# A change to a kernel

A Trainium2 kernel in raw Bass. Each change is traced through the code before it is run; then its result is given, and at the end why.

## The inputs

From the reference program:

~~~python
kernel_name = 'mk_adj_resnorm_d1_adj_r2_06c082'
_drawn_inputs = setup_inputs
def setup_inputs(seed: int=0):
    np.random.seed(seed)
    _w = jnp.asarray
    def _rec_inputs():
        import jax
        import jax.numpy as jnp
        _gk = jax.random.key(seed)
        x = -0.0002928 + 1 * jax.random.normal(jax.random.fold_in(_gk, 1), (8, 2048, 128), jnp.float32)
        _a = jax.random.bernoulli(jax.random.fold_in(_gk, 2), 0.0078125, (8, 2048, 2048))
        _a = jnp.logical_or(_a, jnp.eye(2048, dtype=bool))
        _af = _a.astype(jnp.float32)
        _af = _af * jax.random.uniform(jax.random.fold_in(_gk, 3), (8, 2048, 2048), jnp.float32, 0.05, 1)
        adj = _af
        return (x, adj)
    x, adj = _rec_inputs()
    def _L0_gnn_setup():
        import jax, jax.numpy as jnp
        import numpy as np
        ALPHA = 0.2
        MLP_ALPHA = 0.01
        EPS = 1e-05
        def leaky(x, a):
            return jnp.where(x >= 0, x, a * x)
        key = jax.random.key(seed)
        ks = jax.random.split(key, 12)
        B, N, FIN, FOUT, K = (4, 2048, 128, 128, 64)
        s = 0.05
        return {'h': jax.random.normal(ks[0], (B, N, FIN), jnp.float32), 'adj': jax.random.uniform(ks[1], (B, N, N), jnp.float32), 'W': jax.random.normal(ks[2], (FIN, FOUT), jnp.float32) * s, 'a': jax.random.normal(ks[3], (FOUT, 1), jnp.float32) * s, 'ln_g': jnp.ones((FOUT,), jnp.float32), 'ln_b': jnp.zeros((FOUT,), jnp.float32), 'W1': jax.random.normal(ks[4], (FOUT, FOUT), jnp.float32) * s, 'b1': jnp.zeros((FOUT,), jnp.float32), 'W2': jax.random.normal(ks[5], (FOUT, FOUT), jnp.float32) * s, 'b2': jnp.zeros((FOUT,), jnp.float32), 'W3': jax.random.normal(ks[6], (FOUT, FOUT), jnp.float32) * s, 'b3': jnp.zeros((FOUT,), jnp.float32), 'k': K}
    _L0_gnn_all = _L0_gnn_setup()
    _L0_gnn_in = {k: v for k, v in _L0_gnn_all.items() if k in ('W', 'a', 'ln_g', 'ln_b', 'W1', 'b1', 'W2', 'b2', 'W3', 'b3')}
    del _L0_gnn_all
    return {'x': x, 'adj': adj, 'L0_gnn_W': _L0_gnn_in['W'], 'L0_gnn_a': _L0_gnn_in['a'], 'L0_gnn_ln_g': _L0_gnn_in['ln_g'], 'L0_gnn_ln_b': _L0_gnn_in['ln_b'], 'L0_gnn_W1': _L0_gnn_in['W1'], 'L0_gnn_b1': _L0_gnn_in['b1'], 'L0_gnn_W2': _L0_gnn_in['W2'], 'L0_gnn_b2': _L0_gnn_in['b2'], 'L0_gnn_W3': _L0_gnn_in['W3'], 'L0_gnn_b3': _L0_gnn_in['b3']}
def setup_inputs(seed=0):
    import zlib
    import numpy as np
    out = dict(_drawn_inputs(seed))
    spreads = {'L0_gnn_ln_g': (1.0, 0.2),
     'L0_gnn_ln_b': (0.0, 0.1),
     'L0_gnn_b1': (0.0, 0.1),
     'L0_gnn_b2': (0.0, 0.1),
     'L0_gnn_b3': (0.0, 0.1)}
    factors = {'adj': 6.205, 'L0_gnn_a': 5.857}
    for name, (base, spread) in spreads.items():
        noise = np.random.default_rng([zlib.crc32(name.encode()), seed]).standard_normal(out[name].shape)
        drawn = base * np.exp(spread * noise) if base else spread * noise
        out[name] = jnp.asarray(drawn.astype(out[name].dtype))
    for name, factor in factors.items():
        out[name] = (out[name] * factor).astype(out[name].dtype)
    return out
~~~

## The kernel

This version passes the check below.

~~~python
import concourse.bass as bass
from concourse import mybir
from contextlib import ExitStack
B, N, F, BLK = 8, 2048, 128, 64
P = 128
TG = 4
ROWS = TG * P
GROUPS = B * N // ROWS
GPB = N // ROWS
BG = ROWS // BLK
EPS = 1e-5
SLOPE_E, SLOPE = 0.2, 0.01
FIRST, LAST = -3, GROUPS + 3
LOOP_FROM, LOOP_TO = 5, 29
class Group:
    def __init__(self, i, k):
        self.i, self.k = i, k
    def __add__(self, d):
        return Group(self.i, self.k + d)
    def __sub__(self, d):
        return Group(self.i, self.k - d)
    def real(self):
        return not isinstance(self.i, int) or 0 <= 4 * self.i + self.k < GROUPS
    def ring(self, size):
        return self.k % size
    def batch(self):
        return self.i + self.k // GPB
    def done(self, per=1):
        return self.i * (4 * per) + (self.k + 1) * per
    def dma_done(self, dmas=1):
        return (self.i + self.k // 4 + 1) * (16 * dmas)
def wait(eng, sem, group, per=1):
    if isinstance(group.i, int) and group.done(per) <= 0:
        return
    eng.wait_ge(sem, group.done(per))
def slots(eng, slot, late=0, before=None):
    for n in range(FIRST, LOOP_FROM - late):
        if before and n in before:
            before[n]()
        slot(Group(0, n))
    with eng.Fori(LOOP_FROM // 4, LOOP_TO // 4) as i:
        for k in range(4):
            slot(Group(i, LOOP_FROM % 4 + k - late))
    for n in range(LOOP_TO - late, LAST + 1):
        slot(Group(0, n))
def program(nc, x, adj, W, a, ln_g, ln_b, W1, b1, W2, b2, W3, b3, out):
    f32, bf16 = mybir.dt.float32, mybir.dt.bfloat16
    ALU, ACT, AX = mybir.AluOpType, mybir.ActivationFunctionType, mybir.AxisListType
    ctx = ExitStack()
    with ctx:
        def sb(name, shape, dt=f32):
            return ctx.enter_context(nc.sbuf_tensor(name, shape, dt))
        def ps(name, shape, dt=f32):
            return ctx.enter_context(nc.psum_tensor(name, shape, dt))
        def sem(name):
            return ctx.enter_context(nc.semaphore(name))
        W_sb, W1_sb, W2_sb, W3_sb = (sb(f"{n}_sb", [P, F]) for n in ("W", "W1", "W2", "W3"))
        a_sb, b1_sb, b2_sb = (sb(f"{n}_sb", [P, 1]) for n in ("a", "b1", "b2"))
        g_bc, b_bc, b3_bc = (sb(f"{n}_bc", [P, F]) for n in ("g", "b", "b3"))
        WT = sb("WT", [P, F])
        WW1 = sb("WW1", [P, F])
        W2T, W23 = sb("W2T", [P, F]), sb("W23", [P, F])
        wa_bc = sb("wa_bc", [P, F])
        a_wide = sb("a_wide", [P, P])
        Wc, W3c, b3c = sb("Wc", [P, F]), sb("W3c", [P, F]), sb("b3c", [P, F])
        wmean = sb("wmean", [P, 3])
        ident = sb("ident", [P, P])
        ones_f = sb("ones_f", [P, P])
        ones = sb("ones", [P, P], bf16)
        b3_hi, b3_mid, b3_lo = (sb(f"b3_{n}", [P, F], bf16) for n in ("hi", "mid", "lo"))
        b3_rest, b3_rest2 = sb("b3_rest", [P, F]), sb("b3_rest2", [P, F])
        b3_rows = sb("b3_rows", [P, TG, F], bf16)
        b3_sel = sb("b3_sel", [P, F])
        b3_sel2, b3_sel3, b3_all = sb("b3_sel2", [P, F]), sb("b3_sel3", [P, F]), sb("b3_all", [P, F])
        eps = sb("eps", [P, 1])
        xt = [sb(f"x{i}", [P, TG, F]) for i in range(4)]
        at = [sb(f"adj{i}", [P, TG, BLK]) for i in range(4)]
        xw = [sb(f"xw{i}", [P, TG, F]) for i in range(2)]
        e_x = [sb(f"e_x{i}", [P, TG]) for i in range(2)]
        e_lk = [sb(f"e_lk{i}", [P, TG]) for i in range(2)]
        score = [sb(f"score{i}", [P, TG, BLK]) for i in range(2)]
        smax = [sb(f"smax{i}", [P, TG]) for i in range(2)]
        prob = [sb(f"prob{i}", [P, TG, BLK]) for i in range(2)]
        psum_ = [sb(f"probsum{i}", [P, TG]) for i in range(2)]
        pinv = [sb(f"probinv{i}", [P, TG]) for i in range(2)]
        pT = [sb(f"pT{i}", [P, TG, 2, BLK]) for i in range(2)]
        sx = [sb(f"sx{i}", [P, ROWS]) for i in range(2)]
        y1 = [sb(f"y1_{i}", [P, ROWS]) for i in range(2)]
        y2 = [sb(f"y2_{i}", [P, ROWS]) for i in range(2)]
        up1 = [sb(f"up1_{i}", [P, ROWS]) for i in range(2)]
        b1_up, b2_up = sb("b1_up", [P, 1]), sb("b2_up", [P, 1])
        b1_s, b2_s, b2_all, b2_wide = sb("b1_s", [P, 1]), sb("b2_s", [P, 1]), sb("b2_all", [P, 1]), sb("b2_wide", [P, P])
        junk = sb("junk", [P, 2, TG, F])
        ssq = [sb(f"ssq{i}", [P, TG]) for i in range(2)]
        u = [sb(f"u{i}", [P, TG, F]) for i in range(4)]
        t1 = [sb(f"t{i}", [P, TG, F]) for i in range(2)]
        r = [sb(f"r{i}", [P, TG, F]) for i in range(2)]
        stats = sb("stats", [P, 2, TG, 6])
        mv = [sb(f"mv{i}", [P, TG, 2]) for i in range(2)]
        o = [sb(f"o{i}", [P, TG, F]) for i in range(4)]
        small = lambda n: [[sb(f"{n}{j}{i}", [P, TG]) for i in range(2)] for j in range(2)]
        var, lnv, y0, y0sq, corr, rstd = (small(n) for n in ("var", "lnv", "y0_", "y0sq", "corr", "rstd"))
        nmr = [sb(f"nmr{i}", [P, TG]) for i in range(2)]
        pt_ps = ps("pt_ps", [P, 512])
        sx_ps, y1_ps, y2_ps = ps("sx_ps", [P, 512]), ps("y1_ps", [P, 512]), ps("y2_ps", [P, 512])
        z_ps = [ps(f"z_ps{i}", [P, TG, F]) for i in range(4)]
        wa_loaded = sem("wa_loaded")
        w_loaded = sem("w_loaded")
        const_made = sem("const_made")
        W_turned, W2_turned = sem("W_turned"), sem("W2_turned")
        wa_done, ww1_done = sem("wa_done"), sem("ww1_done")
        b1w2_done, b2w3_done = sem("b1w2_done"), sem("b2w3_done")
        a_wide_made, WT_made, W2T_made = sem("a_wide_made"), sem("WT_made"), sem("W2T_made")
        wa_made = sem("wa_made")
        Wc_made, W3c_made, b1_made, ww1_made = sem("Wc_made"), sem("W3c_made"), sem("b1_made"), sem("ww1_made")
        b2_made, b3_made = sem("b2_made"), sem("b3_made")
        step = sem("step")
        x_loaded = [sem(f"x_loaded{i}") for i in range(4)]
        adj_loaded = [sem(f"adj_loaded{i}") for i in range(4)]
        stored = [sem(f"stored{i}") for i in range(4)]
        xw_made = sem("xw_made")
        e_summed = sem("e_summed")
        e_made = sem("e_made")
        scaled = sem("scaled")
        max_made = sem("max_made")
        shifted = sem("shifted")
        exp_made = sem("exp_made")
        sum_made = sem("sum_made")
        inv_made = sem("inv_made")
        prob_made = sem("prob_made")
        transposed = sem("transposed")
        pT_made = sem("pT_made")
        sx_done = sem("sx_done")
        sx_made = sem("sx_made")
        l1_done = sem("l1_done")
        up1_made = sem("up1_made")
        y1_made = sem("y1_made")
        l2_done = sem("l2_done")
        y2_made = sem("y2_made")
        z_done = sem("z_done")
        ssq_made = sem("ssq_made")
        u_made = sem("u_made")
        t_made = sem("t_made")
        r_made = sem("r_made")
        stats_made = sem("stats_made")
        mv_made = sem("mv_made")
        var_made, ln_made, y0_made, sq_made, corr_made, rstd_made = (
            [sem(f"{n}{j}") for j in range(2)]
            for n in ("var_made", "ln_made", "y0_made", "sq_made", "corr_made", "rstd_made"))
        nmr_made = sem("nmr_made")
        o_made = sem("o_made")
        x_flat = x.rearrange("b n f -> (b n) f")
        out_flat = out.rearrange("b n f -> (b n) f")
        def rows_of(flat, g):
            return bass.AP(tensor=flat.tensor, offset=g.i * (4 * ROWS * F) + g.k * (ROWS * F),
                           ap=[[F, P], [P * F, TG], [1, F]])
        def blocks_of(g, t):
            step = BLK * (N + 1)
            return bass.AP(tensor=adj.tensor, offset=g.batch() * (N * N) + ((g.k % GPB) * BG + t) * step,
                           ap=[[N, BLK], [2 * step, TG], [1, BLK]])
        def wide(v):
            return v[:, :].rearrange("p (s o) -> p s o", o=1).broadcast_to([P, TG, BLK])
        def each_tile(v):
            return v[:, :].rearrange("p (o f) -> p o f", o=1).broadcast_to([P, TG, F])
        block = ctx.enter_context(nc.Block())
        @block.sync
        def _(sync):
            def load(g):
                if not g.real():
                    return
                wait(sync, sx_done, g - 4)
                wait(sync, u_made, g - 4)
                sync.dma_start(xt[g.ring(4)][:, :, :], rows_of(x_flat, g)).then_inc(x_loaded[g.ring(4)], 16)
                wait(sync, scaled, g - 4)
                for t in range(2):
                    sync.dma_start(at[g.ring(4)][BLK * t:BLK * t + BLK, :, :],
                                   blocks_of(g, t)).then_inc(adj_loaded[g.ring(4)], 16)
            def slot(n):
                load(n + 4)
                g = n - 4
                if g.real():
                    wait(sync, o_made, g)
                    sync.dma_start(rows_of(out_flat, g), o[g.ring(4)][:, :, :]).then_inc(stored[g.ring(4)], 16)
            for dst, src in ((W_sb, W), (a_sb, a)):
                sync.dma_start(dst[:, :], src[:, :]).then_inc(wa_loaded, 16)
            load(Group(0, 0))
            column = lambda v: v.rearrange("(p o) -> p o", o=1)
            everywhere = lambda v: v.rearrange("(o f) -> o f", o=1).broadcast_to([P, F])
            for dst, src in ((W3_sb, W3), (b3_bc, everywhere(b3)), (b1_sb, column(b1)), (W1_sb, W1), (W2_sb, W2),
                             (b_bc, everywhere(ln_b)), (b2_sb, column(b2)), (g_bc, everywhere(ln_g))):
                sync.dma_start(dst[:, :], src[:, :]).then_inc(w_loaded, 16)
            slots(sync, slot, late=1)
            for k in range(4):
                sync.wait_ge(stored[k], 16 * (GROUPS // 4))
        @block.gpsimd
        def _(pool):
            pool.memset(ident[:, :], 0.0).then_inc(const_made, 1)
            pool.memset(ones_f[:, :], 1.0).then_inc(const_made, 1)
            pool.wait_ge(const_made, 1)
            pool.affine_select(out=ident[:, :], in_=ident[:, :], compare_op=ALU.not_equal, fill=1.0,
                               base=0, pattern=[[-1, P]], channel_multiplier=1).then_inc(const_made, 1)
            pool.memset(ones[:, :], 1.0).then_inc(const_made, 1)
            pool.memset(eps[:, :], EPS).then_inc(const_made, 1)
            pool.memset(b3_rows[:, :, :], 0.0).then_inc(const_made, 1)
            for i in range(2):
                pool.memset(pT[i][:, :, :, :], 0.0).then_inc(const_made, 1)
            pool.wait_ge(wa_made, 1)
            def slot(n):
                g = n - 4
                if g.real():
                    wait(pool, r_made, g)
                    if not isinstance(g.i, int) or g.k >= 4:
                        pool.wait_ge(stored[g.ring(4)], (g - 4).dma_done())
                g = n + 1
                if g.real():
                    wait(pool, inv_made, g)
                    wait(pool, exp_made, g)
                    pool.tensor_tensor(prob[g.ring(2)][:, :, :], prob[g.ring(2)][:, :, :],
                                       wide(pinv[g.ring(2)]), ALU.mult).then_inc(prob_made, 1)
                g = n + 2
                if g.real():
                    pool.wait_ge(adj_loaded[g.ring(4)], g.dma_done(2))
                    wait(pool, e_made, g)
                    wait(pool, exp_made, g - 2)
                    pool.tensor_tensor(score[g.ring(2)][:, :, :], at[g.ring(4)][:, :, :],
                                       wide(e_lk[g.ring(2)]), ALU.mult).then_inc(scaled, 1)
                g = n + 3
                if g.real():
                    pool.wait_ge(x_loaded[g.ring(4)], g.dma_done())
                    wait(pool, e_summed, g - 2)
                    pool.tensor_tensor(xw[g.ring(2)][:, :, :], xt[g.ring(4)][:, :, :], each_tile(wa_bc),
                                       ALU.mult).then_inc(xw_made, 1)
                g = n + 2
                if g.real():
                    wait(pool, max_made, g)
                    wait(pool, scaled, g)
                    pool.tensor_tensor(score[g.ring(2)][:, :, :], score[g.ring(2)][:, :, :],
                                       wide(smax[g.ring(2)]), ALU.subtract).then_inc(shifted, 1)
                g = n - 4
                if g.real():
                    pool.wait_ge(const_made, 8)
                    wait(pool, rstd_made[1], g)
                    wait(pool, nmr_made, g)
                    for s in range(TG):
                        last = pool.tensor_scalar(o[g.ring(4)][:, s, :], r[g.ring(2)][:, s, :],
                                                  rstd[1][g.ring(2)][:, s:s + 1], nmr[g.ring(2)][:, s:s + 1],
                                                  op0=ALU.mult, op1=ALU.add)
                    last.then_inc(o_made, 1)
            slots(pool, slot)
        @block.vector
        def _(dve):
            V = nc.vector
            steps = 0
            def then(instruction):
                nonlocal steps
                instruction.then_inc(step, 1)
                steps += 1
                dve.wait_ge(step, steps)
            def centre(j, src, dst, made):
                then(V.tensor_reduce(wmean[:, j:j + 1], src[:, :], op=ALU.add, axis=AX.X))
                then(V.tensor_scalar(wmean[:, j:j + 1], wmean[:, j:j + 1], 1.0 / F, None, op0=ALU.mult))
                V.tensor_scalar(dst[:, :], src[:, :], wmean[:, j:j + 1], None, op0=ALU.subtract).then_inc(made, 1)
            dve.wait_ge(wa_loaded, 32)
            dve.wait_ge(const_made, 8)
            V.tensor_scalar(a_wide[:, :], ones_f[:, :], a_sb[:, 0:1], None, op0=ALU.mult).then_inc(a_wide_made, 1)
            dve.wait_ge(W_turned, 1)
            V.tensor_copy(WT[:, :], sx_ps[:, 0:P]).then_inc(WT_made, 1)
            dve.wait_ge(wa_done, 1)
            V.tensor_copy(wa_bc[:, :], y1_ps[:, 0:F]).then_inc(wa_made, 1)
            centre(0, W_sb, Wc, Wc_made)
            def first_layer():
                dve.wait_ge(w_loaded, 16 * 8)
                V.tensor_scalar(b1_s[:, :], b1_sb[:, :], SLOPE, None, op0=ALU.mult).then_inc(b1_made, 1)
                V.tensor_scalar(b1_up[:, :], b1_sb[:, :], 1 - SLOPE, None, op0=ALU.mult).then_inc(b1_made, 1)
                dve.wait_ge(W2_turned, 1)
                V.tensor_copy(W2T[:, :], z_ps[0][:, 0, :]).then_inc(W2T_made, 1)
                dve.wait_ge(ww1_done, 1)
                V.tensor_copy(WW1[:, :], y2_ps[:, 0:F]).then_inc(ww1_made, 1)
                centre(1, W3_sb, W3c, W3c_made)
            def second_layer():
                dve.wait_ge(b1w2_done, 1)
                then(V.tensor_scalar(W23[:, :], z_ps[1][:, 0, :], SLOPE, None, op0=ALU.mult))
                then(V.tensor_tensor(b2_all[:, :], b2_sb[:, :], z_ps[1][:, 1, 0:1], ALU.add))
                then(V.tensor_scalar(b2_s[:, :], b2_all[:, :], SLOPE, None, op0=ALU.mult))
                V.tensor_scalar(b2_up[:, :], b2_all[:, :], 1 - SLOPE, None, op0=ALU.mult).then_inc(b2_made, 1)
                V.tensor_scalar(b2_wide[:, :], ones_f[:, :], b2_s[:, 0:1], None, op0=ALU.mult).then_inc(b2_made, 1)
            def third_layer():
                nonlocal steps
                centre(2, b3_bc, b3c, step)
                steps += 1
                dve.wait_ge(step, steps)
                dve.wait_ge(b2w3_done, 1)
                then(V.tensor_tensor(b3_all[:, :], b3c[:, :], z_ps[0][:, 0, :], ALU.add))
                then(V.tensor_copy(b3_hi[:, :], b3_all[:, :]))
                then(V.tensor_tensor(b3_rest[:, :], b3_all[:, :], b3_hi[:, :], ALU.subtract))
                then(V.tensor_copy(b3_mid[:, :], b3_rest[:, :]))
                then(V.tensor_tensor(b3_rest2[:, :], b3_rest[:, :], b3_mid[:, :], ALU.subtract))
                then(V.tensor_copy(b3_lo[:, :], b3_rest2[:, :]))
                then(V.tensor_scalar(b3_sel[:, :], b3_hi[:, :], ident[:, 0:1], None, op0=ALU.mult))
                then(V.scalar_tensor_tensor(b3_sel2[:, :], b3_mid[:, :], ident[:, 1:2], b3_sel[:, :],
                                            op0=ALU.mult, op1=ALU.add))
                then(V.scalar_tensor_tensor(b3_sel3[:, :], b3_lo[:, :], ident[:, 2:3], b3_sel2[:, :],
                                            op0=ALU.mult, op1=ALU.add))
                V.tensor_copy(b3_rows[:, :, :], each_tile(b3_sel3)).then_inc(b3_made, 1)
            def newton(j, g, step):
                q = g.ring(2)
                if step == 0:
                    wait(dve, y0_made[j], g)
                    V.tensor_tensor(y0sq[j][q][:, :], y0[j][q][:, :], y0[j][q][:, :], ALU.mult).then_inc(sq_made[j], 1)
                elif step == 1:
                    wait(dve, sq_made[j], g)
                    V.scalar_tensor_tensor(corr[j][q][:, :], y0sq[j][q][:, :], -0.5, var[j][q][:, :],
                                           op0=ALU.mult, op1=ALU.mult).then_inc(corr_made[j], 1)
                else:
                    wait(dve, corr_made[j], g)
                    V.scalar_tensor_tensor(rstd[j][q][:, :], corr[j][q][:, :], 1.5, y0[j][q][:, :],
                                           op0=ALU.add, op1=ALU.mult).then_inc(rstd_made[j], 1)
            def slot(n):
                up, front, ahead = n + 1, n + 2, n + 3
                n2, n3, n4 = n - 2, n - 3, n - 4
                if up.real():
                    q = up.ring(2)
                    wait(dve, exp_made, up)
                    V.tensor_reduce(psum_[q][:, :], prob[q][:, :, :], op=ALU.add, axis=AX.X).then_inc(sum_made, 1)
                if up.real():
                    q = up.ring(2)
                    wait(dve, sum_made, up)
                    V.reciprocal(pinv[q][:, :], psum_[q][:, :]).then_inc(inv_made, 1)
                if n.real():
                    dve.wait_ge(x_loaded[n.ring(4)], n.dma_done())
                    wait(dve, r_made, n - 4)
                    V.tensor_tensor(u[n.ring(4)][:, :, :], xt[n.ring(4)][:, :, :], each_tile(b_bc),
                                    ALU.add).then_inc(u_made, 1)
                if n3.real():
                    q = n3.ring(2)
                    wait(dve, rstd_made[0], n3)
                    wait(dve, r_made, n3 - 2)
                    for s in range(TG):
                        last = V.scalar_tensor_tensor(t1[q][:, s, :], z_ps[n3.ring(4)][:, s, :], rstd[0][q][:, s:s + 1],
                                                      g_bc[:, :], op0=ALU.mult, op1=ALU.mult)
                    last.then_inc(t_made, 1)
                if n4.real():
                    newton(1, n4, 0)
                if front.real():
                    q = front.ring(2)
                    wait(dve, scaled, front)
                    wait(dve, shifted, front - 2)
                    V.tensor_reduce(smax[q][:, :], score[q][:, :, :], op=ALU.max, axis=AX.X).then_inc(max_made, 1)
                if n4.real():
                    newton(1, n4, 1)
                if n3.real():
                    q = n3.ring(2)
                    wait(dve, t_made, n3)
                    wait(dve, u_made, n3)
                    wait(dve, o_made, n3 - 2)
                    V.tensor_tensor(r[q][:, :, :], t1[q][:, :, :], u[n3.ring(4)][:, :, :], ALU.add).then_inc(r_made, 1)
                if n4.real():
                    newton(1, n4, 2)
                if n3.real():
                    q = n3.ring(2)
                    wait(dve, r_made, n3)
                    wait(dve, mv_made, n3 - 2)
                    for s in range(TG):
                        last = V.bn_stats(stats[:, q, s, :], r[q][:, s, :])
                    last.then_inc(stats_made, 1)
                if n4.real():
                    q = n4.ring(2)
                    wait(dve, rstd_made[1], n4)
                    V.scalar_tensor_tensor(nmr[q][:, :], mv[q][:, :, 0], -1.0, rstd[1][q][:, :],
                                           op0=ALU.mult, op1=ALU.mult).then_inc(nmr_made, 1)
                if n2.real():
                    q = n2.ring(2)
                    wait(dve, ssq_made, n2, TG)
                    V.tensor_scalar(var[0][q][:, :], ssq[q][:, :], 1.0 / F, EPS, op0=ALU.mult,
                                    op1=ALU.add).then_inc(var_made[0], 1)
                if n.real():
                    q = n.ring(2)
                    wait(dve, up1_made, n)
                    wait(dve, z_done, n - 2)
                    V.scalar_tensor_tensor(y1[q][:, :], y1_ps[:, :], SLOPE, up1[q][:, :],
                                           op0=ALU.mult, op1=ALU.add).then_inc(y1_made, 1)
                if n3.real():
                    q = n3.ring(2)
                    dve.wait_ge(const_made, 8)
                    wait(dve, stats_made, n3)
                    wait(dve, nmr_made, n3 - 2)
                    for s in range(TG):
                        last = V.bn_aggr(mv[q][:, s, :], stats[:, q, s, :])
                    last.then_inc(mv_made, 1)
                if n2.real():
                    newton(0, n2, 0)
                if n3.real():
                    q = n3.ring(2)
                    wait(dve, mv_made, n3)
                    V.tensor_scalar(var[1][q][:, :], mv[q][:, :, 1], EPS, None, op0=ALU.add).then_inc(var_made[1], 1)
                if n2.real():
                    wait(dve, var_made[0], n2)
                    newton(0, n2, 1)
                if n2.real():
                    newton(0, n2, 2)
                if ahead.real():
                    q = ahead.ring(2)
                    wait(dve, e_summed, ahead)
                    wait(dve, scaled, ahead - 2)
                    V.scalar_tensor_tensor(e_lk[q][:, :], e_x[q][:, :], SLOPE_E, e_x[q][:, :],
                                           op0=ALU.mult, op1=ALU.max).then_inc(e_made, 1)
            slots(dve, slot, before={FIRST + 1: first_layer, 0: second_layer, 1: third_layer})
        @block.scalar
        def _(act):
            S = nc.scalar
            act.preload_act_table_set("natural_log_exp_and_others")
            def root(j, g):
                q = g.ring(2)
                wait(act, var_made[j], g)
                S.activation(lnv[j][q][:, :], var[j][q][:, :], ACT.Ln).then_inc(ln_made[j], 1)
            def root_exp(j, g):
                q = g.ring(2)
                wait(act, ln_made[j], g)
                if j == 0:
                    wait(act, rstd_made[j], g - 2)
                S.activation(y0[j][q][:, :], lnv[j][q][:, :], ACT.Exp, scale=-0.5).then_inc(y0_made[j], 1)
            def squares(g, tiles):
                q = g.ring(2)
                wait(act, z_done, g)
                wait(act, var_made[0], g - 2)
                for s in tiles:
                    wait(act, ssq_made, g - 2, TG)
                    S.activation(junk[:, q, s, :], z_ps[g.ring(4)][:, s, :], ACT.Square,
                                 accum_out=ssq[q][:, s:s + 1]).then_inc(ssq_made, 1)
            def slot(n):
                front, up, ahead, prev, n2, n4 = n + 2, n + 1, n + 3, n - 1, n - 2, n - 4
                if n2.real():
                    squares(n2, (0, 1))
                if n4.real():
                    root(1, n4)
                if n4.real():
                    root_exp(1, n4)
                if n.real():
                    q = n.ring(2)
                    wait(act, sx_done, n)
                    wait(act, z_done, n - 2)
                    S.activation(sx[q][:, :], sx_ps[:, :], ACT.Copy).then_inc(sx_made, 1)
                if n2.real():
                    squares(n2, (2, 3))
                    q = n2.ring(2)
                    wait(act, ssq_made, n2, TG)
                    S.activation(lnv[0][q][:, :], ssq[q][:, :], ACT.Ln, scale=1.0 / F, bias=eps[:, 0:1]).then_inc(ln_made[0], 1)
                if prev.real():
                    q = prev.ring(2)
                    wait(act, l2_done, prev)
                    wait(act, z_done, prev - 2)
                    S.activation(y2[q][:, :], y2_ps[:, :], ACT.Relu, bias=b2_up[:, 0:1],
                                 scale=1 - SLOPE).then_inc(y2_made, 1)
                if n.real():
                    q = n.ring(2)
                    wait(act, l1_done, n)
                    wait(act, y1_made, n - 2)
                    S.activation(up1[q][:, :], y1_ps[:, :], ACT.Relu, bias=b1_up[:, 0:1],
                                 scale=1 - SLOPE).then_inc(up1_made, 1)
                if n2.real():
                    root_exp(0, n2)
                if up.real():
                    q = up.ring(2)
                    wait(act, transposed, up)
                    wait(act, sx_done, up - 2)
                    for half in range(2):
                        for t in range(2):
                            last = S.activation(
                                pT[q][BLK * t:BLK * t + BLK, half:TG:2, t, :],
                                pt_ps[BLK * half:BLK * half + BLK, 0:2 * P].rearrange(
                                    "p (h t i) -> p h t i", h=2, t=2)[:, :, t, :], ACT.Copy)
                    last.then_inc(pT_made, 1)
                ahead = n + 3
                if ahead.real():
                    q = ahead.ring(2)
                    wait(act, xw_made, ahead)
                    wait(act, e_made, ahead - 2)
                    for s in range(TG):
                        last = S.activation(xw[q][:, s, :], xw[q][:, s, :], ACT.Identity, accum_out=e_x[q][:, s:s + 1])
                    last.then_inc(e_summed, 1)
                if front.real():
                    q = front.ring(2)
                    wait(act, shifted, front)
                    wait(act, transposed, front - 2)
                    S.activation(prob[q][:, :, :], score[q][:, :, :], ACT.Exp).then_inc(exp_made, 1)
            def eps_made():
                act.wait_ge(const_made, 8)
            def b1_ready():
                act.wait_ge(b1_made, 2)
            def b2_ready():
                act.wait_ge(b2_made, 2)
            slots(act, slot, before={FIRST: eps_made, 0: b1_ready, 1: b2_ready})
        @block.tensor
        def _(pe):
            T = nc.tensor
            pe.wait_ge(wa_loaded, 32)
            pe.wait_ge(const_made, 3)
            T.transpose(sx_ps[:, 0:P], W_sb[:, :], ident[:, :]).then_inc(W_turned, 1)
            pe.wait_ge(a_wide_made, 1)
            pe.wait_ge(WT_made, 1)
            T.matmul(y1_ps[:, 0:F], a_wide[:, :], WT[:, :], start=True, stop=True).then_inc(wa_done, 1)
            pe.wait_ge(w_loaded, 16 * 8)
            T.transpose(z_ps[0][:, 0, :], W2_sb[:, :], ident[:, :]).then_inc(W2_turned, 1)
            T.matmul(y2_ps[:, 0:F], WT[:, :], W1_sb[:, :], start=True, stop=True).then_inc(ww1_done, 1)
            pe.wait_ge(W2T_made, 1)
            pe.wait_ge(W3c_made, 1)
            T.matmul(z_ps[1][:, 0, :], W2T[:, :], W3c[:, :], start=True, stop=True)
            pe.wait_ge(b1_made, 1)
            T.matmul(z_ps[1][:, 1, 0:1], W2_sb[:, :], b1_s[:, :], start=True, stop=True).then_inc(b1w2_done, 1)
            def ww1_ready():
                pe.wait_ge(ww1_made, 1)
            def b2_on_w3():
                pe.wait_ge(b2_made, 2)
                T.matmul(z_ps[0][:, 0, :], b2_wide[:, :], W3c[:, :], start=True, stop=True).then_inc(b2w3_done, 1)
            def layer(out_ps, weights, rhs):
                return T.matmul(out_ps[:, :], weights[:, :], rhs[:, :], start=True, stop=True)
            def slot(n):
                up, prev = n + 1, n - 1
                if n.real():
                    q = n.ring(2)
                    wait(pe, pT_made, n)
                    pe.wait_ge(x_loaded[n.ring(4)], n.dma_done())
                    wait(pe, sx_made, n - 1)
                    for s in range(TG):
                        last = T.matmul(sx_ps[:, s * P:(s + 1) * P], xt[n.ring(4)][:, s, :],
                                        pT[q][:, s, :, :].rearrange("p t i -> p (t i)"), start=True, stop=True)
                    last.then_inc(sx_done, 1)
                if prev.real():
                    wait(pe, y1_made, prev)
                    wait(pe, y2_made, prev - 1)
                    layer(y2_ps, W2_sb, y1[prev.ring(2)]).then_inc(l2_done, 1)
                if prev.real():
                    q = prev.ring(2)
                    if isinstance(n.i, int) and n.k == 1:
                        pe.wait_ge(Wc_made, 1)
                        pe.wait_ge(b3_made, 1)
                    wait(pe, t_made, prev - 4)
                    T.matmul(z_ps[prev.ring(4)][:, :, :].rearrange("p s f -> p (s f)"), ones[:, :],
                             b3_rows[:, :, :].rearrange("p s f -> p (s f)"), start=True, stop=False)
                    for s in range(TG):
                        T.matmul(z_ps[prev.ring(4)][:, s, :], sx[q][:, s * P:(s + 1) * P], Wc[:, :], start=False, stop=False)
                if n.real():
                    wait(pe, sx_made, n)
                    wait(pe, y1_made, n - 1)
                    layer(y1_ps, WW1, sx[n.ring(2)]).then_inc(l1_done, 1)
                if up.real():
                    q = up.ring(2)
                    wait(pe, prob_made, up)
                    wait(pe, pT_made, up - 1)
                    for h in range(2):
                        last = T.transpose(pt_ps[:, h * P:(h + 1) * P],
                                           prob[q][:, 2 * h:2 * h + 2, :].rearrange("p t j -> p (t j)"), ident[:, :])
                    last.then_inc(transposed, 1)
                if prev.real():
                    q = prev.ring(2)
                    for s in range(TG):
                        T.matmul(z_ps[prev.ring(4)][:, s, :], y1[q][:, s * P:(s + 1) * P], W23[:, :], start=False, stop=False)
                    wait(pe, y2_made, prev)
                    for s in range(TG):
                        last = T.matmul(z_ps[prev.ring(4)][:, s, :], y2[q][:, s * P:(s + 1) * P], W3c[:, :], start=False,
                                        stop=s == TG - 1)
                    last.then_inc(z_done, 1)
            slots(pe, slot, before={0: ww1_ready, 1: b2_on_w3})
_NAMES = ["x", "adj"] + ["L0_gnn_" + n for n in ("W", "a", "ln_g", "ln_b", "W1", "b1", "W2", "b2", "W3", "b3")]
def kernel(**inputs):
    import numpy as np
    import concourse.bacc as bacc
    from concourse.bass_utils import run_bass_kernel_spmd
    nc = bacc.Bacc("TRN2", target_bir_lowering=False, num_devices=1)
    arrays, args = {}, []
    for name in _NAMES:
        array = np.ascontiguousarray(inputs[name])
        arrays[f"in_{name}"] = array
        args.append(nc.dram_tensor(f"in_{name}", array.shape, mybir.dt.from_np(array.dtype), kind="ExternalInput").ap())
    args.append(nc.dram_tensor("out", (B, N, F), mybir.dt.float32, kind="ExternalOutput").ap())
    program(nc, *args)
    done = run_bass_kernel_spmd(nc, [arrays], core_ids=[0])
    return done.results[0]["out"]
~~~

## The check

Each version is built for the chip and then run in the instruction-level simulator with its race detector on. The run must end, and the outputs must be finite and agree with the reference within bounds. A version can fail by a data race, a semaphore race, a deadlock, NaN or inf, wrong values, a read of memory that it has not written, or a refusal by the build. The simulator fills memory that was never written with NaN and refuses most reads of bytes that still belong to an earlier tile.

## Change 1, to the kernel above

~~~diff
--- before.py
+++ after.py
@@ -21,6 +21,11 @@
         return Group(self.i, self.k - d)
     def real(self):
         return not isinstance(self.i, int) or 0 <= 4 * self.i + self.k < GROUPS
+    def pair_real(self):
+        return not isinstance(self.i, int) or 0 <= 4 * self.i + self.k <= GROUPS
+    def norms(self):
+        inner = not isinstance(self.i, int)
+        return 0 if inner or self.k < GROUPS else 1, 2 if inner or self.k > 0 else 1
     def ring(self, size):
         return self.k % size
     def batch(self):
@@ -72,7 +77,6 @@
         b3_rows = sb("b3_rows", [P, TG, F], bf16)
         b3_sel = sb("b3_sel", [P, F])
         b3_sel2, b3_sel3, b3_all = sb("b3_sel2", [P, F]), sb("b3_sel3", [P, F]), sb("b3_all", [P, F])
-        eps = sb("eps", [P, 1])
         xt = [sb(f"x{i}", [P, TG, F]) for i in range(4)]
         at = [sb(f"adj{i}", [P, TG, BLK]) for i in range(4)]
         xw = [sb(f"xw{i}", [P, TG, F]) for i in range(2)]
@@ -98,7 +102,7 @@
         stats = sb("stats", [P, 2, TG, 6])
         mv = [sb(f"mv{i}", [P, TG, 2]) for i in range(2)]
         o = [sb(f"o{i}", [P, TG, F]) for i in range(4)]
-        small = lambda n: [[sb(f"{n}{j}{i}", [P, TG]) for i in range(2)] for j in range(2)]
+        small = lambda n: [sb(f"{n}{i}", [P, 2, TG]) for i in range(2)]
         var, lnv, y0, y0sq, corr, rstd = (small(n) for n in ("var", "lnv", "y0_", "y0sq", "corr", "rstd"))
         nmr = [sb(f"nmr{i}", [P, TG]) for i in range(2)]
         pt_ps = ps("pt_ps", [P, 512])
@@ -144,9 +148,9 @@
         r_made = sem("r_made")
         stats_made = sem("stats_made")
         mv_made = sem("mv_made")
-        var_made, ln_made, y0_made, sq_made, corr_made, rstd_made = (
-            [sem(f"{n}{j}") for j in range(2)]
-            for n in ("var_made", "ln_made", "y0_made", "sq_made", "corr_made", "rstd_made"))
+        var_made = [sem(f"var_made{j}") for j in range(2)]
+        ln_made, y0_made, sq_made, corr_made, rstd_made = (
+            sem(n) for n in ("ln_made", "y0_made", "sq_made", "corr_made", "rstd_made"))
         nmr_made = sem("nmr_made")
         o_made = sem("o_made")
         x_flat = x.rearrange("b n f -> (b n) f")
@@ -200,7 +204,6 @@
             pool.affine_select(out=ident[:, :], in_=ident[:, :], compare_op=ALU.not_equal, fill=1.0,
                                base=0, pattern=[[-1, P]], channel_multiplier=1).then_inc(const_made, 1)
             pool.memset(ones[:, :], 1.0).then_inc(const_made, 1)
-            pool.memset(eps[:, :], EPS).then_inc(const_made, 1)
             pool.memset(b3_rows[:, :, :], 0.0).then_inc(const_made, 1)
             for i in range(2):
                 pool.memset(pT[i][:, :, :, :], 0.0).then_inc(const_made, 1)
@@ -238,12 +241,12 @@
                                        wide(smax[g.ring(2)]), ALU.subtract).then_inc(shifted, 1)
                 g = n - 4
                 if g.real():
-                    pool.wait_ge(const_made, 8)
-                    wait(pool, rstd_made[1], g)
+                    pool.wait_ge(const_made, 7)
+                    wait(pool, rstd_made, g + 1)
                     wait(pool, nmr_made, g)
                     for s in range(TG):
                         last = pool.tensor_scalar(o[g.ring(4)][:, s, :], r[g.ring(2)][:, s, :],
-                                                  rstd[1][g.ring(2)][:, s:s + 1], nmr[g.ring(2)][:, s:s + 1],
+                                                  rstd[(g + 1).ring(2)][:, 1, s:s + 1], nmr[g.ring(2)][:, s:s + 1],
                                                   op0=ALU.mult, op1=ALU.add)
                     last.then_inc(o_made, 1)
             slots(pool, slot)
@@ -261,7 +264,7 @@
                 then(V.tensor_scalar(wmean[:, j:j + 1], wmean[:, j:j + 1], 1.0 / F, None, op0=ALU.mult))
                 V.tensor_scalar(dst[:, :], src[:, :], wmean[:, j:j + 1], None, op0=ALU.subtract).then_inc(made, 1)
             dve.wait_ge(wa_loaded, 32)
-            dve.wait_ge(const_made, 8)
+            dve.wait_ge(const_made, 7)
             V.tensor_scalar(a_wide[:, :], ones_f[:, :], a_sb[:, 0:1], None, op0=ALU.mult).then_inc(a_wide_made, 1)
             dve.wait_ge(W_turned, 1)
             V.tensor_copy(WT[:, :], sx_ps[:, 0:P]).then_inc(WT_made, 1)
@@ -302,19 +305,20 @@
                 then(V.scalar_tensor_tensor(b3_sel3[:, :], b3_lo[:, :], ident[:, 2:3], b3_sel2[:, :],
                                             op0=ALU.mult, op1=ALU.add))
                 V.tensor_copy(b3_rows[:, :, :], each_tile(b3_sel3)).then_inc(b3_made, 1)
-            def newton(j, g, step):
+            def newton(g, step):
                 q = g.ring(2)
+                at = slice(*g.norms())
                 if step == 0:
-                    wait(dve, y0_made[j], g)
-                    V.tensor_tensor(y0sq[j][q][:, :], y0[j][q][:, :], y0[j][q][:, :], ALU.mult).then_inc(sq_made[j], 1)
+                    wait(dve, y0_made, g)
+                    V.tensor_tensor(y0sq[q][:, at, :], y0[q][:, at, :], y0[q][:, at, :], ALU.mult).then_inc(sq_made, 1)
                 elif step == 1:
-                    wait(dve, sq_made[j], g)
-                    V.scalar_tensor_tensor(corr[j][q][:, :], y0sq[j][q][:, :], -0.5, var[j][q][:, :],
-                                           op0=ALU.mult, op1=ALU.mult).then_inc(corr_made[j], 1)
+                    wait(dve, sq_made, g)
+                    V.scalar_tensor_tensor(corr[q][:, at, :], y0sq[q][:, at, :], -0.5, var[q][:, at, :],
+                                           op0=ALU.mult, op1=ALU.mult).then_inc(corr_made, 1)
                 else:
-                    wait(dve, corr_made[j], g)
-                    V.scalar_tensor_tensor(rstd[j][q][:, :], corr[j][q][:, :], 1.5, y0[j][q][:, :],
-                                           op0=ALU.add, op1=ALU.mult).then_inc(rstd_made[j], 1)
+                    wait(dve, corr_made, g)
+                    V.scalar_tensor_tensor(rstd[q][:, at, :], corr[q][:, at, :], 1.5, y0[q][:, at, :],
+                                           op0=ALU.add, op1=ALU.mult).then_inc(rstd_made, 1)
             def slot(n):
                 up, front, ahead = n + 1, n + 2, n + 3
                 n2, n3, n4 = n - 2, n - 3, n - 4
@@ -322,40 +326,49 @@
                     q = up.ring(2)
                     wait(dve, exp_made, up)
                     V.tensor_reduce(psum_[q][:, :], prob[q][:, :, :], op=ALU.add, axis=AX.X).then_inc(sum_made, 1)
+                if n3.pair_real():
+                    newton(n3, 0)
                 if up.real():
                     q = up.ring(2)
                     wait(dve, sum_made, up)
                     V.reciprocal(pinv[q][:, :], psum_[q][:, :]).then_inc(inv_made, 1)
+                if n3.pair_real():
+                    newton(n3, 1)
                 if n.real():
                     dve.wait_ge(x_loaded[n.ring(4)], n.dma_done())
                     wait(dve, r_made, n - 4)
                     V.tensor_tensor(u[n.ring(4)][:, :, :], xt[n.ring(4)][:, :, :], each_tile(b_bc),
                                     ALU.add).then_inc(u_made, 1)
-                if n3.real():
-                    q = n3.ring(2)
-                    wait(dve, rstd_made[0], n3)
-                    wait(dve, r_made, n3 - 2)
-                    for s in range(TG):
-                        last = V.scalar_tensor_tensor(t1[q][:, s, :], z_ps[n3.ring(4)][:, s, :], rstd[0][q][:, s:s + 1],
-                                                      g_bc[:, :], op0=ALU.mult, op1=ALU.mult)
-                    last.then_inc(t_made, 1)
-                if n4.real():
-                    newton(1, n4, 0)
+                if n3.pair_real():
+                    newton(n3, 2)
                 if front.real():
                     q = front.ring(2)
                     wait(dve, scaled, front)
                     wait(dve, shifted, front - 2)
                     V.tensor_reduce(smax[q][:, :], score[q][:, :, :], op=ALU.max, axis=AX.X).then_inc(max_made, 1)
+                if n3.real():
+                    q = n3.ring(2)
+                    wait(dve, rstd_made, n3)
+                    wait(dve, r_made, n3 - 2)
+                    for s in range(TG):
+                        last = V.scalar_tensor_tensor(t1[q][:, s, :], z_ps[n3.ring(4)][:, s, :],
+                                                      rstd[q][:, 0, s:s + 1], g_bc[:, :], op0=ALU.mult, op1=ALU.mult)
+                    last.then_inc(t_made, 1)
                 if n4.real():
-                    newton(1, n4, 1)
+                    wait(dve, rstd_made, n3)
+                    V.scalar_tensor_tensor(nmr[n4.ring(2)][:, :], mv[n4.ring(2)][:, :, 0], -1.0, rstd[n3.ring(2)][:, 1, :],
+                                           op0=ALU.mult, op1=ALU.mult).then_inc(nmr_made, 1)
                 if n3.real():
                     q = n3.ring(2)
                     wait(dve, t_made, n3)
                     wait(dve, u_made, n3)
                     wait(dve, o_made, n3 - 2)
                     V.tensor_tensor(r[q][:, :, :], t1[q][:, :, :], u[n3.ring(4)][:, :, :], ALU.add).then_inc(r_made, 1)
-                if n4.real():
-                    newton(1, n4, 2)
+                if n2.real():
+                    q = n2.ring(2)
+                    wait(dve, ssq_made, n2, TG)
+                    V.tensor_scalar(var[q][:, 0, :], ssq[q][:, :], 1.0 / F, EPS, op0=ALU.mult,
+                                    op1=ALU.add).then_inc(var_made[0], 1)
                 if n3.real():
                     q = n3.ring(2)
                     wait(dve, r_made, n3)
@@ -363,62 +376,47 @@
                     for s in range(TG):
                         last = V.bn_stats(stats[:, q, s, :], r[q][:, s, :])
                     last.then_inc(stats_made, 1)
-                if n4.real():
-                    q = n4.ring(2)
-                    wait(dve, rstd_made[1], n4)
-                    V.scalar_tensor_tensor(nmr[q][:, :], mv[q][:, :, 0], -1.0, rstd[1][q][:, :],
-                                           op0=ALU.mult, op1=ALU.mult).then_inc(nmr_made, 1)
-                if n2.real():
-                    q = n2.ring(2)
-                    wait(dve, ssq_made, n2, TG)
-                    V.tensor_scalar(var[0][q][:, :], ssq[q][:, :], 1.0 / F, EPS, op0=ALU.mult,
-                                    op1=ALU.add).then_inc(var_made[0], 1)
+                if ahead.real():
+                    q = ahead.ring(2)
+                    wait(dve, e_summed, ahead)
+                    wait(dve, scaled, ahead - 2)
+                    V.scalar_tensor_tensor(e_lk[q][:, :], e_x[q][:, :], SLOPE_E, e_x[q][:, :],
+                                           op0=ALU.mult, op1=ALU.max).then_inc(e_made, 1)
+                if n3.real():
+                    q = n3.ring(2)
+                    dve.wait_ge(const_made, 7)
+                    wait(dve, stats_made, n3)
+                    wait(dve, nmr_made, n3 - 2)
+                    for s in range(TG):
+                        last = V.bn_aggr(mv[q][:, s, :], stats[:, q, s, :])
+                    last.then_inc(mv_made, 1)
+                if n3.real():
+                    wait(dve, mv_made, n3)
+                    V.tensor_scalar(var[n2.ring(2)][:, 1, :], mv[n3.ring(2)][:, :, 1], EPS, None,
+                                    op0=ALU.add).then_inc(var_made[1], 1)
                 if n.real():
                     q = n.ring(2)
                     wait(dve, up1_made, n)
                     wait(dve, z_done, n - 2)
                     V.scalar_tensor_tensor(y1[q][:, :], y1_ps[:, :], SLOPE, up1[q][:, :],
                                            op0=ALU.mult, op1=ALU.add).then_inc(y1_made, 1)
-                if n3.real():
-                    q = n3.ring(2)
-                    dve.wait_ge(const_made, 8)
-                    wait(dve, stats_made, n3)
-                    wait(dve, nmr_made, n3 - 2)
-                    for s in range(TG):
-                        last = V.bn_aggr(mv[q][:, s, :], stats[:, q, s, :])
-                    last.then_inc(mv_made, 1)
-                if n2.real():
-                    newton(0, n2, 0)
-                if n3.real():
-                    q = n3.ring(2)
-                    wait(dve, mv_made, n3)
-                    V.tensor_scalar(var[1][q][:, :], mv[q][:, :, 1], EPS, None, op0=ALU.add).then_inc(var_made[1], 1)
-                if n2.real():
-                    wait(dve, var_made[0], n2)
-                    newton(0, n2, 1)
-                if n2.real():
-                    newton(0, n2, 2)
-                if ahead.real():
-                    q = ahead.ring(2)
-                    wait(dve, e_summed, ahead)
-                    wait(dve, scaled, ahead - 2)
-                    V.scalar_tensor_tensor(e_lk[q][:, :], e_x[q][:, :], SLOPE_E, e_x[q][:, :],
-                                           op0=ALU.mult, op1=ALU.max).then_inc(e_made, 1)
             slots(dve, slot, before={FIRST + 1: first_layer, 0: second_layer, 1: third_layer})
         @block.scalar
         def _(act):
             S = nc.scalar
             act.preload_act_table_set("natural_log_exp_and_others")
-            def root(j, g):
+            def root(g):
                 q = g.ring(2)
-                wait(act, var_made[j], g)
-                S.activation(lnv[j][q][:, :], var[j][q][:, :], ACT.Ln).then_inc(ln_made[j], 1)
-            def root_exp(j, g):
+                at = slice(*g.norms())
+                wait(act, var_made[1], g - 1)
+                if g.real():
+                    wait(act, var_made[0], g)
+                S.activation(lnv[q][:, at, :], var[q][:, at, :], ACT.Ln).then_inc(ln_made, 1)
+            def root_exp(g):
                 q = g.ring(2)
-                wait(act, ln_made[j], g)
-                if j == 0:
-                    wait(act, rstd_made[j], g - 2)
-                S.activation(y0[j][q][:, :], lnv[j][q][:, :], ACT.Exp, scale=-0.5).then_inc(y0_made[j], 1)
+                at = slice(*g.norms())
+                wait(act, ln_made, g)
+                S.activation(y0[q][:, at, :], lnv[q][:, at, :], ACT.Exp, scale=-0.5).then_inc(y0_made, 1)
             def squares(g, tiles):
                 q = g.ring(2)
                 wait(act, z_done, g)
@@ -428,13 +426,9 @@
                     S.activation(junk[:, q, s, :], z_ps[g.ring(4)][:, s, :], ACT.Square,
                                  accum_out=ssq[q][:, s:s + 1]).then_inc(ssq_made, 1)
             def slot(n):
-                front, up, ahead, prev, n2, n4 = n + 2, n + 1, n + 3, n - 1, n - 2, n - 4
+                front, up, ahead, prev, n2 = n + 2, n + 1, n + 3, n - 1, n - 2
                 if n2.real():
                     squares(n2, (0, 1))
-                if n4.real():
-                    root(1, n4)
-                if n4.real():
-                    root_exp(1, n4)
                 if n.real():
                     q = n.ring(2)
                     wait(act, sx_done, n)
@@ -442,9 +436,6 @@
                     S.activation(sx[q][:, :], sx_ps[:, :], ACT.Copy).then_inc(sx_made, 1)
                 if n2.real():
                     squares(n2, (2, 3))
-                    q = n2.ring(2)
-                    wait(act, ssq_made, n2, TG)
-                    S.activation(lnv[0][q][:, :], ssq[q][:, :], ACT.Ln, scale=1.0 / F, bias=eps[:, 0:1]).then_inc(ln_made[0], 1)
                 if prev.real():
                     q = prev.ring(2)
                     wait(act, l2_done, prev)
@@ -457,8 +448,6 @@
                     wait(act, y1_made, n - 2)
                     S.activation(up1[q][:, :], y1_ps[:, :], ACT.Relu, bias=b1_up[:, 0:1],
                                  scale=1 - SLOPE).then_inc(up1_made, 1)
-                if n2.real():
-                    root_exp(0, n2)
                 if up.real():
                     q = up.ring(2)
                     wait(act, transposed, up)
@@ -470,7 +459,8 @@
                                 pt_ps[BLK * half:BLK * half + BLK, 0:2 * P].rearrange(
                                     "p (h t i) -> p h t i", h=2, t=2)[:, :, t, :], ACT.Copy)
                     last.then_inc(pT_made, 1)
-                ahead = n + 3
+                if n2.pair_real():
+                    root(n2)
                 if ahead.real():
                     q = ahead.ring(2)
                     wait(act, xw_made, ahead)
@@ -478,18 +468,18 @@
                     for s in range(TG):
                         last = S.activation(xw[q][:, s, :], xw[q][:, s, :], ACT.Identity, accum_out=e_x[q][:, s:s + 1])
                     last.then_inc(e_summed, 1)
+                if n2.pair_real():
+                    root_exp(n2)
                 if front.real():
                     q = front.ring(2)
                     wait(act, shifted, front)
                     wait(act, transposed, front - 2)
                     S.activation(prob[q][:, :, :], score[q][:, :, :], ACT.Exp).then_inc(exp_made, 1)
-            def eps_made():
-                act.wait_ge(const_made, 8)
             def b1_ready():
                 act.wait_ge(b1_made, 2)
             def b2_ready():
                 act.wait_ge(b2_made, 2)
-            slots(act, slot, before={FIRST: eps_made, 0: b1_ready, 1: b2_ready})
+            slots(act, slot, before={0: b1_ready, 1: b2_ready})
         @block.tensor
         def _(pe):
             T = nc.tensor
~~~

### Trace

1. The diff, in its order.
 - `Group` gains `pair_real` (0..32 inclusive) and `norms` (a slice of the new axis).
 - The `eps` tile is removed.
 - `var, lnv, y0, y0sq, corr, rstd` become two ring tiles of `[P, 2, TG]` each.
 - `ln_made, y0_made, sq_made, corr_made, rstd_made` become single semaphores; `var_made` stays a pair.
 - GpSimd: the eps memset goes, `const_made` 8 becomes 7, and the output scale reads `rstd[(g+1).ring(2)][:, 1, ...]`.
 - VectorE: `newton` works on a pair; the slot is reordered (newton steps, t1, nmr, var0, e_lk, bn_aggr, var1, y1).
 - ScalarE: `root`/`root_exp` cover a pair at n2, `root` stands before the `xw` accumulation, `root_exp` after it; `eps_made` is dropped.

2. Constants. The GpSimd increments of `const_made` are now ident, ones_f, affine_select, ones, b3_rows and two pT memsets: 1+1+1+1+1+2 = 7. The waits for 7 match the total, and TensorE's wait for 3 still covers the affine_select as before, since no memset ahead of it moved. `eps` has no reader left: the Ln with `bias=eps[:, 0:1]` is gone.

3. Does dropping `eps_made` leave ScalarE's pT write unordered after the GpSimd memset of pT? The first pT write is at slot -1, behind `wait(act, transposed, up)`. TensorE's transpose waits `prob_made`, made by GpSimd after `pool.wait_ge(wa_made, 1)`. VectorE makes `wa_made` after `dve.wait_ge(const_made, 7)`. So the memsets are complete through that chain; closed.

4. Indices of the pair. GROUPS = 16384/512 = 32. For `Group(0, 0)`: `norms` gives (0, 1), only the first norm. For `Group(0, 1)`: (0, 2). For `Group(0, 32)`: (1, 2). Loop trips run i = 1..6, k = 1..4, so n = 5..28, n2 = 3..26, n3 = 2..25, all with both halves, so (0, 2) is right. Pair 32 falls to ScalarE at n = 34 and VectorE at n = 35, which is LAST. Counts: `rstd_made` rises once per pair, 33 in all, and `wait(pool, rstd_made, g + 1)` for g = 31 asks 33. Those agree.

5. Bytes written before reading. At slot 2, var0 of group 0 is written into `var[0][:, 0, :]`, and `root(0)` reads only slice 0:1. At slot 3, var0 of group 1 and var1 of group 0 go to `var[1]`, both halves, and `root(1)` reads both after waiting for both semaphores. No unwritten half is read.

6. ScalarE, slot n, in queue order: squares 0-1; sx; squares 2-3; y2; up1; pT; `root(n2)`; then `ahead = n + 3` with `last.then_inc(e_summed, 1)`; `root_exp(n2)`; exp of front. `root` begins with `wait(act, var_made[1], g - 1)`, where g = n2, so it asks for the variance of group n3.

7. VectorE, slot n, in queue order: sum(n+1); newton step 0, reciprocal, newton step 1; u; newton step 2; max(front); t1(n3); nmr(n4); r(n3); var0(n2); bn_stats(n3); then e_lk under `wait(dve, e_summed, ahead)`; then bn_aggr(n3); then var1 with `.then_inc(var_made[1], 1)`; last y1(n).

8. Question: can ScalarE's `root(n2)` and VectorE's e_lk of the same slot wait on each other? Trips by hand:
 - Slot -3: ahead = 0, ScalarE raises `e_summed` to 1; n2 = -5 is not a pair. VectorE asks 1. No cycle.
 - Slot 2: `root(Group(0, 0))` asks `var_made[1]` for group -1: done = 0, so `wait` returns. It asks `var_made[0]` for 1, and VectorE's var0(0) of slot 2 stands before e_lk. ScalarE proceeds to `e_summed` = 6 for ahead = 5; VectorE's e_lk of slot 2 asks 6. No cycle.
 - Slot 3: n2 = 1, n3 = 0, ahead = 6. `root(Group(0, 1))` asks `var_made[1]` >= 1. The only increment of `var_made[1]` is the var1 instruction, first reached in VectorE's slot 3 because n3 = 0 first becomes real there. Ahead of it in that same slot is `wait(dve, e_summed, ahead)`, asking 0 + (6 + 1) = 7.

9. Who supplies the seventh `e_summed`? Increments come once per ScalarE slot with ahead 0, 1, ..., that is slots -3 to 2 give 6. The seventh is in ScalarE's slot 3, after `root(n2)` in the stream. So ScalarE sits at `var_made[1]` >= 1 (value 0) and VectorE sits at `e_summed` >= 7 (value 6). No other engine increments either semaphore.

10. Could the later instruction pass the blocked one? The Trainium skill's PSUM page states that the ScalarE and VectorE queues are strict FIFO, and both waits are printed in each engine's own program before the needed work. Neither can go round. In the old order bn_aggr and var1 preceded e_lk, and ScalarE's second root ran for n4, so the edge did not exist.

11. Is slot 3 reached cleanly? VectorE's waits there before e_lk: `exp_made` for 4 comes from ScalarE slot 2; `y0_made` for pair 0 from ScalarE slot 2 `root_exp(0)`; `scaled` for 5 from GpSimd slot 3, needing `e_made` for 5 from VectorE slot 2. `ssq_made` for group 1 asks 8, and ScalarE's squares(1) stand before its `root`. ScalarE's up1(3) needs `l1_done` for 3, and that needs sx(3) and y1(2), made in VectorE slot 2. pT(4) needs `transposed` for 4, resting on GpSimd prob(4), whose `inv_made` stands early in VectorE slot 3. Both engines therefore reach the crossed waits, or stop no later than them.

12. Earlier faults? The first reuse of a `var` ring tile comes at slot 4; slots up to 3 only fill fresh halves, and t1(0) waits `rstd_made` for pair 0. nmr and the output scale need n4 real, from slot 4. Nothing found precedes the stop.

13. Weighing. The crossed waits at slot 3 do not depend on timing: `var_made[1]` >= 1 follows `e_summed` >= 7 on VectorE, and `e_summed` 7 follows `var_made[1]` >= 1 on ScalarE. The forecast is a deadlock, on every schedule.

Verdict before the run: it deadlocks (chance of passing: 2 in 100).

### Result

The version deadlocked.

~~~text
DeadlockException: Deadlock detected!
simulate(): machine quiescent with 5 timeline(s) still parked — deadlock:
  Core 0: DVE waits for ACT, ACT waits for DVE.
  The program has branches, so an instruction said to be still to come may never run.
  Core 0: DVE is stuck at I-708 (EventSemaphore, just before kernel.py:383): e_summed (Sem133) is 6 and must be >= 7. ACT I-1395 (Activation, kernel.py:469) would add 1, but comes 6 instructions after I-1388, where ACT is stuck; 5 more instructions would add to it.
  Core 0: ACT is stuck at I-1388 (EventSemaphore, just before kernel.py:414): var_made1 (Sem159) is 0 and must be >= 1. DVE I-717 (TensorScalarPtr, kernel.py:395) would add 1, but comes 7 instructions after I-708, where DVE is stuck; 11 more instructions would add to it.
  Core 0: SP is stuck at I-2226 (FusedRegOps, just before kernel.py:177): u_made (Sem153) is 4 and must be >= 5. DVE I-731 (TensorTensor, kernel.py:340) would add 1, but comes 15 instructions after I-708, where DVE is stuck; 7 more instructions would add to it.
  Core 0: PE is stuck at I-1913 (EventSemaphore, just before kernel.py:506): y1_made (Sem148) is 3 and must be >= 4. DVE I-720 (TensorScalarPtr, kernel.py:401) would add 1, but comes 9 instructions after I-708, where DVE is stuck; 8 more instructions would add to it.
  Core 0: PL is stuck at I-330 (EventSemaphore, just before kernel.py:221): inv_made (Sem140) is 5 and must be >= 6. DVE I-726 (Reciprocal, kernel.py:334) would add 1, but comes 12 instructions after I-708, where DVE is stuck; 6 more instructions would add to it.
~~~

## Trying a fix

Steps 8 and 9 found it: DVE stops at `e_summed` 6 of 7, ACT at `var_made1` 0 of 1. The SP, PE and PL lines are followers. Placing `root(n2)` after the `e_summed` increment breaks the ring and keeps VectorE's new order.

~~~diff
--- before.py
+++ after.py
@@ -460,6 +460,4 @@
                                     "p (h t i) -> p h t i", h=2, t=2)[:, :, t, :], ACT.Copy)
                     last.then_inc(pT_made, 1)
-                if n2.pair_real():
-                    root(n2)
                 if ahead.real():
                     q = ahead.ring(2)
@@ -470,4 +468,5 @@
                     last.then_inc(e_summed, 1)
                 if n2.pair_real():
+                    root(n2)
                     root_exp(n2)
                 if front.real():
~~~

ScalarE now raises `e_summed` for n + 3 before asking for the variance of n - 3, so VectorE passes e_lk and reaches var1. The exponential of `front` still follows, but nothing up to var1 in that VectorE slot needs it. All counts and tile sizes stay. The risk is a race on the paired ring tiles that the stop hid; their reuses appear covered by `y0_made`, `rstd_made` and `o_made`. Chance of passing: 90 in 100.

The patched version passed the check.

The run confirms that the crossed waits were the deadlock, and that the check reports no race or other fault behind the stop; the patched version was not run on a chip. The patch cures the deadlock. It gives up one placement of the change: `root` no longer stands ahead of the `xw` accumulation, so `root` and `root_exp` are adjacent. By the code, moving e_lk below var1 on VectorE would also break the cycle.

## Why change 1 failed

The deciding rule is in the code: in each engine's stream the wait stands before the increment that the other needs. The Trainium skill's PSUM page calls the ScalarE and VectorE queues strict FIFO, so a chip would hang as well (not run). Before the change e_lk was VectorE's last instruction in the slot, and ScalarE's `root(1, n4)` read a variance made in the slot before.

The trace in hindsight. The forecast of a deadlock was right, and by the real cause. Step 8 found the crossed waits by hand, step 9 counted the missing increment, and step 10 closed the way round with the FIFO rule.

The result settles step 11's doubt about whether slot 3 is reached cleanly: the message stops VectorE and ScalarE at those two waits and no earlier. The patched version's pass bears out the pair counts of step 4 and the written halves of step 5, which the stop had kept from running to the end.

To carry over. When a stage on one engine comes to need a value another engine makes in the same slot, or a wait is moved ahead of the instruction that makes such a value, list both engines' waits and increments for the first slot in which both are real, and check that the two engines do not each wait ahead of the increment the other needs.
